# A change to a kernel

A Trainium2 kernel in raw Bass. Each change is traced through the code before it is run; then its result is given, and at the end why.

## The inputs

From the reference program:

~~~python
kernel_name = 'mk_adaln_attn_ffn_d1_seqx_r4_5e171e'
~~~

The reference program's inputs, by name, type and shape:

~~~text
x: float32 [64, 64, 512]
itok_B_1_198: int32 [64]
itok_Bx257_0_4111: int32 [64, 257]
itok_B_37_3939: int32 [64]
L0_cond_weights: float32 [200, 64, 64]
L0_attn_A_log: float32 [512, 16]
L0_attn_D: float32 [512]
L0_attn_x_proj_w: float32 [160, 512]
L0_attn_dt_proj_w: float32 [512, 128]
L0_attn_dt_proj_b: float32 [512]
L0_cond2_Wq: float32 [512, 512]
L0_cond2_Wk: float32 [256, 512]
L0_cond2_Wv: float32 [256, 512]
L0_cond2_Wo: float32 [512, 512]
L0_cond2_q_norm_scale: float32 [64]
L0_cond2_k_norm_scale: float32 [64]
L0_cond2_k_blocks: float32 [4112, 4, 16, 64]
L0_cond2_v_blocks: float32 [4112, 4, 16, 64]
L0_ffn_w_r: float32 [512]
L0_ffn_b_r: float32 []
L0_ffn_w1: float32 [512, 2048]
L0_ffn_b1: float32 [2048]
L0_ffn_w2: float32 [2048, 512]
L0_ffn_b2: float32 [512]
~~~

## The kernel

This version passes the check below. Parts that the changes do not touch are left out, as marked.

~~~python
from contextlib import ExitStack
import numpy as np
import concourse.bass as bass
from concourse import mybir
F32 = mybir.dt.float32
I32 = mybir.dt.int32
ALU = mybir.AluOpType
ACT = mybir.ActivationFunctionType
AX = mybir.AxisListType
P = 128
B, T, D = 64, 64, 512
NTOK = B * T
NCH = D // P
# ... lines 14 to 17 left out
NG = NTOK // GRP
# ... lines 19 to 37 left out
NHALF = 4 * D // SUB
NROUTE = D // P
# ... lines 40 to 44 left out
DF = 4 * D
# ... lines 46 to 53 left out
def wait(eng, sem, value):
    if value > 0:
        eng.wait_ge(sem, value)
# ... lines 57 to 71 left out
def scan_block(nc, A, S, W, out):
    with ExitStack() as ctx:
        def sb(name, shape, dt=F32):
            return ctx.enter_context(nc.sbuf_tensor(name, shape, dt))
        def sem(name):
            return ctx.enter_context(nc.semaphore(name))
# ... lines 78 to 90 left out
        w_dt = sb("w_dt", [P, D])
# ... lines 92 to 100 left out
        x1_rows = sb("x1_rows", [P, 2, D])
        f_wo, f_w1 = sb("f_wo", [P, NCH, P]), sb("f_w1", [P, NCH, SUB])
        f_out, r_out, w_r = sb("f_out", [P, SUB]), sb("r_out", [P, P]), sb("w_r", [P, NCH])
        x_pair = [sb(f"x_pair{i}", [P, D]) for i in range(2)]
# ... lines 105 to 220 left out
        class Parts:
            def __init__(self, t, q):
# ... lines 223 to 233 left out
                self.second = ([], [2, 3], [4, 5])[s] if s < 3 else [s + 3] if s <= NG - 4 else []
# ... lines 235 to 244 left out
        def _(sp):
# ... lines 246 to 263 left out
            def load_bc(t, q):
# ... lines 265 to 268 left out
                sp.dma_start(bc[p][:, 8 * hf:8 * hf + 8, :, :].rearrange("p n b t -> p (n b t)"),
                             S["bc"][bass.ds(2 * t + q // 2 + 1, 1), 16 * hf:16 * hf + 16, :]
                             .rearrange("o r t -> (o r t)").partition_broadcast(P)).then_inc(ld_bc[p][hf], 16)
            def load_xt(t, q):
                p = (q // 2 + 1) % 2
                wait(sp, pe_res, NCH * (2 * t + q // 2))
                sp.dma_start(xt[p][:], A["x_tp"][:, :, bass.ds((2 * t + q // 2 + 1) * SUB, SUB)]).then_inc(ld_xt[p], 16)
# ... lines 276 to 292 left out
            def quarter(t, h, q, parts):
# ... lines 294 to 317 left out
                if parts.fourth:
# ... lines 319 to 323 left out
                    sp.dma_start(S["q"][bass.ds(g * GRP, GRP), :], qg[p][:]).then_inc(st_q[p], 16)
                    if s < 4 * NT:
                        wait(sp, pool_k, 5 * (g + 1))
                        sp.dma_start(S["kv_new"][bass.ds(g * GRP, GRP), :], kvg[p][:]).then_inc(st_kv[p], 16)
# ... lines 328 to 380 left out
        def _(pool):
            def weights(g, p):
                wait(pool, wpair_ok, 2 * g - 2)
                pool.tensor_copy(w_now[p][:], w_idx[:, bass.ds(g, 1)]).then_inc(wnow_ok, 1)
                wait(pool, wnow_ok, g + 1)
                pool.indirect_dma_start(w_rows[p][:], None, A["w_cond"],
                                        bass.IndirectOffsetOnAxis(ap=w_now[p][:, :], axis=0)
                                        ).then_inc(ld_w[p], 16)
            def rms(g, p, stored):
# ... lines 390 to 394 left out
                pool.tensor_tensor(n_r2[:], n_r3[:], three_half[:], ALU.add).then_inc(pool_nt, 1)
# ... lines 396 to 398 left out
                pool.tensor_tensor(qg[p][:, D:QW], n_r2[:, G:G + H], n_r0[:, G:G + H], ALU.mult).then_inc(pool_qr, 1)
            def step(g):
                pool.wait_ge(act_sp, 2 * (g + 1))
                to = delta[g // 4 % 2][:, :, GRP * (g % 4):GRP * (g % 4) + GRP]
                pool.tensor_tensor(to, to, sp_a[g % 2][:], ALU.add).then_inc(pool_dl, 1)
            def first_step(g, hf):
                pool.wait_ge((act_sph, act_sp)[hf], 2 * (g + 1))
                to = delta[0][:, 2 * hf:2 * hf + 2, GRP * g:GRP * g + GRP]
                pool.tensor_tensor(to, to, sp_a[g][:, 2 * hf:2 * hf + 2, :], ALU.add
                                   ).then_inc((pool_dh, pool_dl)[hf], 1)
            def key_tables(g):
                wait(pool, pool_k, 5 * g)
                for out, table, i in ((k_cos, cos, 0), (k_sin, sin, 1)):
                    pool.tensor_tensor(
                        out[:].rearrange("p (a f) -> p a f", a=2),
                        table[:, bass.ds(g * HALF, HALF)].unsqueeze(1).to_broadcast([P, 2, HALF]),
                        one_ks[:, i, :].rearrange("p (a f) -> p a f", a=2), ALU.mult).then_inc(pool_kt, 1)
            def keys(g, p):
# ... lines 417 to 431 left out
                pool.tensor_tensor(kvg[p][:, 0:G * HD].rearrange("p (g d) -> p g d", g=G), k_n[:], k_rot[:],
                                   ALU.add).then_inc(pool_k, 1)
            def gather_first(n):
# ... lines 435 to 444 left out
                pool.indirect_dma_start(kv_tile(kv_at, b)[:, c, :], None, A["kv_rows"],
                                        bass.IndirectOffsetOnAxis(ap=idx_old[:, c, b:b + 1], axis=0)
                                        ).then_inc(ld_old[b], 16)
            def quarter(t, h, q, parts):
                s = 4 * t + q
                for k in range(8):
# ... lines 451 to 469 left out
                    if k == (2 if len(parts.second) > 1 else 4):
                        for g in parts.second[:1]:
                            step(g)
                    if k == 5:
                        for g in parts.second[1:]:
# ... lines 475 to 490 left out
            def gather_first_new(b):
# ... lines 492 to 494 left out
                for c in range(NKC):
                    pool.indirect_dma_start(kv_tile(kv_at, b)[:, c, :], None, S["kv_new"],
                                            bass.IndirectOffsetOnAxis(ap=idx_new[:, c, b:b + 1], axis=0),
# ... lines 498 to 504 left out
            for i, (lo, n, rows) in enumerate(((0, NSLOT, A["table_win"]), (NSLOT, NWC, A["table_own"]))):
                pool.indirect_dma_start(found_i[:, lo:lo + n], None, rows,
                                        bass.IndirectOffsetOnAxis(ap=found_at[:, i:i + 1], axis=0)
# ... lines 508 to 522 left out
        def _(act):
# ... lines 524 to 547 left out
            def add_bias(g):
                i, at = place(g)
                before = g // 2 - 3
                act.wait_ge(pe_z, g + 1)
                wait(act, pool_dl, g - 1)
                wait(act, dve_du, 2 * before)
                wait(act, act_exp, 16 * before)
                for c in range(NCH):
                    z = project_bank(g)[:, GRP * c:GRP * c + GRP]
                    nc.scalar.activation(delta[i][:, c, at], z, ACT.Relu, bias=dt_bias[:, c:c + 1])
                    za = nc.scalar.activation(sp_a[g % 2][:, c, :], z, ACT.Abs, bias=dt_bias[:, c:c + 1])
                za.then_inc(act_z, 1)
# ... lines 560 to 583 left out
            def quarter(t, h, q, parts):
# ... lines 585 to 625 left out
                def take_q():
# ... lines 627 to 630 left out
                    nc.scalar.copy(qg[p][:, 0:D], pro).then_inc(act_q, 1)
# ... lines 632 to 674 left out
                for k in range(8):
# ... lines 676 to 682 left out
                    if k == 0:
                        for g in parts.first[:1]:
                            weight_blocks(g)
                        for g in parts.second[:1]:
# ... lines 687 to 689 left out
                    if k == 1:
                        for g in parts.second[1:]:
                            add_bias(g)
# ... lines 693 to 703 left out
                    if k == 3:
                        for g in parts.second[:1]:
# ... lines 706 to 710 left out
                    if k == 4:
                        for g in parts.first[:1]:
                            take_x(g)
                        for g in parts.second[1:]:
# ... lines 715 to 724 left out
                    if k == 5:
                        for g in parts.first[:1]:
                            add_bias(g)
# ... lines 728 to 743 left out
            def take_last(n):
# ... lines 745 to 758 left out
                else:
                    act.wait_ge(st_q[p], 16 * (g // 2))
                    nc.scalar.copy(qg[p][:, 0:D], last_bank[n]).then_inc(act_lc, 1)
# ... lines 762 to 782 left out
            for g in range(2):
                add_bias(g)
# ... lines 785 to 789 left out
        def _(dve):
# ... lines 791 to 797 left out
            nc.vector.tensor_scalar(w_idx[:], cond_f, 64.0, part, ALU.mult, ALU.add).then_inc(at_ok, 1)
# ... lines 799 to 809 left out
            v.tensor_tensor(found_at[:, 1:2], q_blk[:, 0:1], own_at, ALU.add).then_inc(at_ok, 1)
            chained(v.tensor_scalar(first, lens_f, -float(WINDOW - 1), 0.0, ALU.add, ALU.max))
# ... lines 812 to 815 left out
            v.tensor_tensor(found_at[:, 0:1], first[:, 0:1], win_at, ALU.add).then_inc(at_ok, 1)
            chained(v.scalar_tensor_tensor(rest, q_blk, -float(BLOCK), lens_f, ALU.mult, ALU.add))
            chained(v.tensor_scalar(tau, tau0, rest[:, 0:1], None, ALU.subtract))
            chained(v.scalar_tensor_tensor(mask_at[:], first, float(BLOCK), lens_f, ALU.mult, ALU.subtract))
            chained(v.tensor_scalar(mask_at[:], mask_at[:], WINDOW / 2 - 0.5, None, ALU.add))
            assert count[0] == C_AT
            def covered():
# ... lines 823 to 825 left out
                chained(v.tensor_scalar(token, tau, tok0[:, 0:1], None, ALU.add))
            def compare_ids():
                dve.wait_ge(c_pe, 1)
                v.tensor_scalar(idx_old[:], row_blk, float(BLOCK), off_in[0:KC, 0:1], ALU.mult, ALU.add
# ... lines 830 to 852 left out
            def last_writers():
# ... lines 854 to 856 left out
                v.scalar_tensor_tensor(idx_new[:].rearrange("p c b -> p (c b)"), winner, -1.0, far, ALU.add, ALU.add
                                       ).then_inc(idx_ok, 1)
            def angles():
                link(nc.vector.tensor_scalar(pos_f[:], len_f, part, None, ALU.add))
# ... lines 861 to 863 left out
                link(nc.vector.tensor_scalar(turns, ang, float(1 / (2 * np.pi)), MAGIC, ALU.mult, ALU.add))
                link(nc.vector.tensor_scalar(turns, turns, MAGIC, None, ALU.subtract))
            def remainders():
                link(nc.vector.scalar_tensor_tensor(rem, turns, -TWO_PI[0], ang, ALU.mult, ALU.add))
                link(nc.vector.scalar_tensor_tensor(rem, turns, -TWO_PI[1], rem, ALU.mult, ALU.add))
                link(nc.vector.scalar_tensor_tensor(rem, turns, -TWO_PI[2], rem, ALU.mult, ALU.add))
                nc.vector.tensor_scalar(rem, rem, 3.1415925, -3.1415925, ALU.min, ALU.max).then_inc(c_sin, 1)
            def scales():
                nc.vector.tensor_scalar(one_ks[:, 0, :], k_scale[:, 0, :], 1.0, None, ALU.add)
                nc.vector.tensor_scalar(one_ks[:, 1, 0:HALF], k_scale[:, 1, 0:HALF], -1.0, -1.0, ALU.mult, ALU.add)
                link(nc.vector.tensor_scalar(one_ks[:, 1, HALF:HD], k_scale[:, 1, HALF:HD], 1.0, None, ALU.add))
# ... lines 875 to 901 left out
            def last_groups():
                for n, (g, i) in enumerate(LAST):
                    p, w = g % 2, G if i else H
                    raw = last_raw[n] if i else qg[p][:, 0:D]
# ... lines 906 to 920 left out
                    if not i:
                        v.scalar_tensor_tensor(qg[p][:, D:QW], r3, 1.5, r0, ALU.add, ALU.mult).then_inc(dve_lk, 1)
                        continue
                    link(v.scalar_tensor_tensor(rs, r3, 1.5, r0, ALU.add, ALU.mult))
# ... lines 925 to 934 left out
                    v.tensor_tensor(k_to, k_in, k_by, ALU.add).then_inc(dve_lk, 1)
            def quarter(t, h, q, parts):
                s = 4 * t + q
                after = (t, h, q + 1) if q < 3 else (t + 1, 1 - h, 0)
                for k in range(8):
# ... lines 940 to 943 left out
                    if parts.scan:
# ... lines 945 to 948 left out
                        nc.vector.tensor_tensor_scan(states, decay[k % 2], states, 0.0, ALU.mult, ALU.add
# ... lines 950 to 972 left out
        def _(pe):
# ... lines 974 to 1032 left out
            def quarter(t, h, q, parts):
                s = 4 * t + q
                def project_qkv(j, i):
# ... lines 1036 to 1045 left out
                    mm = nc.tensor.matmul(pro, x1[b][:, j, at:at + GRP], w_qkv[:, j, D * i:D * i + D],
# ... lines 1047 to 1055 left out
                def last_start(j):
# ... lines 1057 to 1061 left out
                    nc.tensor.matmul(last_bank[1], x1[1][:, j, at:at + GRP], w_qkv[:, j, D * i:D * i + D],
                                     start=(j == 0), stop=False)
                def last_groups():
                    pe.wait_ge(act_x1, NCH * 2 * NT)
                    for n in range(1, len(LAST)):
# ... lines 1067 to 1070 left out
                        for j in range(NCH - 1 if n == 1 else 0, NCH):
                            mm = nc.tensor.matmul(last_bank[n], x1[1][:, j, at:at + GRP], w_qkv[:, j, D * i:D * i + D],
# ... lines 1073 to 1134 left out
                                        at = SUB * b + P * g
                                        mm = nc.tensor.matmul(yc[g], u[h][:, c, at:at + P], diag_d[:, c, :],
                                                              start=False, stop=False, skip_group_check=True)
                                    mm.then_inc(pe_res, 1)
                                pe.wait_ge(pool_hc, e + 1)
                            for g in range(2):
                                mm = nc.tensor.matmul(yc[g], hid[:, e % RING, i, P * g:P * g + P], ident[:], start=False,
                                                      stop=(k % 4 == 3 and i == 3), is_transpose=True,
                                                      skip_group_check=True)
                    if parts.scan:
                        mm.then_inc(pe_hc, 1)
            pe.wait_ge(s_ident, 16)
            project_u(0)
            project_u(1)
            project_x(0)
            spread_own()
            project_x(1)
            project_dt(0)
            project_dt(1)
            spread_window()
            count_later()
            take_last()
            quarters(pe, quarter)
def attention_ffn_block(nc, A, S, W, out):
    LAST = NG - 1
    NTL = NG // 4
    NH = NF // 2
    with ExitStack() as ctx:
        def sb(name, shape, dt=F32):
            return ctx.enter_context(nc.sbuf_tensor(name, shape, dt))
        def sem(name):
            return ctx.enter_context(nc.semaphore(name))
        psum = ctx.enter_context(nc.psum_tensor("attn_psum", [P, 8, 512], F32))
        k_bank = psum[:, 0, 0:NKEY]
        q_bank = psum[:, 0, :]
        score = [psum[:, 1 + i, 0:NKEY] for i in range(2)]
        o_bank = psum[:, 4, :].rearrange("p (c t) -> p c t", c=4)
        a_bank = psum[:, 5, :]
        ident = W["ident"]
        w_or = sb("w_or", [P, D])
        b_r = sb("b_r", [P, 1])
        one_qs = sb("one_qs", [P, 2, HD])
        q_scale, dist, q_in, rope = early_tiles(W["early"])
        own = sb("own", [P, P])
        before = sb("before", [P, P])
        slot_no = sb("slot_no", [P, 1])
        at = 3 * HD + QW
        slot_own, tok_no = W["early"][1][:, at:at + P], W["early"][1][:, at + P:at + 2 * P]
        mask_at, idx_old, idx_new = W["mask_at"], W["idx_old"], W["idx_new"]
        kv = [kv_tile(W["kv_at"], i) for i in range(NKV)]
        q_n = sb("q_n", [P, H, HD])
        q_rot = sb("q_rot", [P, H, HD])
        at = NKEY + QW + HD
        q_cos = W["early"][0][:, at:at + HD]
        q_sin = sb("q_sin", [P, HD])
        q_t = [sb(f"q_t{i}", [P, 2, 2, 2, T]) for i in range(2)]
        k_t = [sb(f"k_t{i}", [P, 2, NKEY]) for i in range(2)]
        mask = [sb(f"mask{i}", [P, NKEY]) for i in range(2)]
        prob = [sb(f"prob{i}", [P, NKEY]) for i in range(4)]
        p_t = [sb(f"p_t{i}", [KC, NKC, P]) for i in range(2)]
        ntop = [sb(f"ntop{i}", [P, 1]) for i in range(4)]
        total = [sb(f"total{i}", [P, 1]) for i in range(4)]
        share = [sb(f"share{i}", [P, 1]) for i in range(4)]
        o_t = sb("o_t", [P, 4, P])
        a_sb = sb("a_sb", [P, D])
        r_junk = sb("r_junk", [P, D])
        r_s = sb("r_s", [P, 1])
        r_tok = sb("r_tok", [P, 1])
        r_idx = [sb(f"r_idx{i}", [P, 1], I32) for i in range(4)]
        r_own, r_gt, r_eq, r_rank = (sb(n, [P, 1]) for n in ("r_own", "r_gt", "r_eq", "r_rank"))
        keep_t = [sb(f"keep_t{i}", [P, P]) for i in range(2)]
        x_rows = [sb(f"x_rows{i}", [P, D]) for i in range(2)]
        w1, w2 = W["w1"], W["w2"]
        at = 3 * HD + QW + 2 * P
        b1, b1_half = W["early"][1][:, at:at + NF], W["early"][1][:, at + NF:at + 2 * NF]
        b2 = sb("b2", [P, D])
        xs_in = sb("xs_in", [P, NCH, FT])
# ... lines 1212 to 1218 stand in the diff
        early_half_ok = sem("early_half")
        ld_old, ld_q, ld_kv = W["ld_old"], W["ld_q"], W["ld_kv"]
        st_a = [sem(f"st_a{i}") for i in range(2)]
        ld_xg = [sem(f"ld_xg{i}") for i in range(2)]
        pe_kq, pe_sc, pe_pt, pe_pv = sem("pe_kq"), sem("pe_sc"), sem("pe_pt"), sem("pe_pv")
        pe_a, pe_row, pe_rank, pe_xt = sem("pe_a"), sem("pe_row"), sem("pe_rank"), sem("pe_xt")
        act_kq = sem("act_kq")
        act_far, act_e, act_pt = sem("act_far"), sem("act_e"), sem("act_pt")
        act_o, act_a, act_xt = sem("act_o"), sem("act_a"), sem("act_xt")
# ... lines 1228 to 1234 stand in the diff
        dve_in, dve_hid, dve_y = sem("dve_in"), sem("dve_hid"), sem("dve_y")
        NC, NLATE = 3, 9
        block = ctx.enter_context(nc.Block())
        class Parts:
            def __init__(self, m):
                self.own = m is None or m <= LAST
                self.nxt = m is None or m < LAST
                self.load = m is None or m + 2 <= LAST
                self.prev = m is None or 1 <= m <= LAST + 1
                self.prev2 = m is None or 2 <= m <= LAST + 2
                self.first = m is None or 4 <= m < 4 * NTL + 4
                self.second = m is None or 8 <= m
        def pairs(eng, pair):
            for m in range(NG + 7):
                pair(m, m // 4, m % 4, Parts(m))
        def unit(u):
            return u // 4, u // 2 % 2, u % 2
        def kq_use(m, b, gp):
            return 5 * m + (0, 2, 3, 4)[2 * b + gp]
        def first_pairs(m):
            return isinstance(m, int) and m < 5
        def p_bank(m, u):
            at = 6 if first_pairs(m) and u % 2 else 3
            return psum[0:KC, at, 0:NKC * P]
        def last_tile(t):
            return isinstance(t, int) and t == NTL - 1
        def h_bank(t, s):
            return psum[:, 1 if last_tile(t) and s % 2 else 6, :]
        def y_bank(t, tt):
            return psum[:, 2 if last_tile(t) and tt else 7, :]
        @block.sync
        def _(sp):
            def load_q(m, h):
                wait(sp, dve_q, 3 * (m - 2) + 1)
                sp.dma_start(q_in[h][:], S["q"][bass.ds(m * GRP, GRP), :]).then_inc(ld_q[h], 16)
                sp.dma_start(rope[h][:, 0, :], S["cos"][:, bass.ds(m * HALF, HALF)]).then_inc(ld_q[h], 16)
                sp.dma_start(rope[h][:, 1, :], S["sin"][:, bass.ds(m * HALF, HALF)]).then_inc(ld_q[h], 16)
            def store_a(m, j):
                wait(sp, act_a, m + 1)
                sp.dma_start(S["a"][P * m:P * m + P, :], a_sb[:]).then_inc(st_a[j % 2], 16)
            def load_w1(n):
                sp.dma_start(w1[:, n, :], S["w1"][:, n, :]).then_inc(ld_w1, 16)
            def pair(m, i, j, parts):
                h = j % 2
                if parts.load:
                    load_q(m + 2, h)
                if isinstance(m, int) and 1 <= m < 2 * NCH:
                    n, c = NF // NCH, m - NCH
                    sp.wait_ge(pe_sc, 8 * m + 2)
                    if m < NCH:
                        load_w1(m)
                    for c in ((), (0,), (1,), (2, 3))[max(c, 0)]:
                        sp.dma_start(W["w2"][:, n * c:n * c + n, :], A["w2"][:, n * c:n * c + n, :]).then_inc(s_w, 16)
                if parts.prev:
                    store_a(m - 1, (j - 1) % 4)
            for dst, src in ((own, A["own"]), (before, A["before"]), (slot_no, A["slot_no"]),
                             (b1, A["b1"]), (slot_own, A["slot_own"]), (tok_no, A["tok_no"])):
                sp.dma_start(dst[:], src).then_inc(s_late, 16)
            sp.dma_start(b_r[:], A["b_r"].partition_broadcast(P)).then_inc(s_late, 16)
            sp.dma_start(b2[:], A["b2"].partition_broadcast(P)).then_inc(s_late, 16)
            sp.dma_start(w_or[:], S["w_or"][0].partition_broadcast(P)).then_inc(s_late, 16)
            load_w1(0)
            pairs(sp, pair)
            for k in range(2):
                sp.wait_ge(st_a[k], 16 * NG // 2)
        @block.gpsimd
        def _(pool):
            def gather_old(b, s):
                wait(pool, pe_pv, 4 * (b + 1 - NKV))
                for c in range(NKC):
                    pool.indirect_dma_start(kv[s][:, c, :], None, A["kv_rows"],
                                            bass.IndirectOffsetOnAxis(ap=idx_old[:, c, b:b + 1], axis=0)
                                            ).then_inc(ld_old[s], 16)
            def gather_new(i, s):
                wait(pool, ld_old[s], 16 * NKC * (i + 1))
                for c in range(NKC):
                    pool.indirect_dma_start(kv[s][:, c, :], None, S["kv_new"],
                                            bass.IndirectOffsetOnAxis(ap=idx_new[:, c, NKV * i + s:NKV * i + s + 1], axis=0),
                                            bounds_check=NTOK - 1, oob_is_err=False).then_inc(ld_kv[s], 16)
            def gather(i, s):
                gather_old(NKV * i + s, s)
                if s:
                    gather_new(i, s - 1)
                else:
                    gather_new(i - 1, NKV - 1)
            def gather_rows(t, tt):
                wait(pool, dve_keep, 2 * (4 * t + 2 * tt + 2))
                for h in range(2):
                    wait(pool, st_a[h], 16 * (2 * t + tt + 1))
                wait(pool, pe_xt, 2 * t + tt - 1)
# ... lines 1325 to 1335 stand in the diff
                        gather_rows(i - 1, 0)
                    if i == 1 and s == 7:
                        gather_rows(0, 1)
                    if s == 1 and i > 2:
# ... lines 1340 to 1346 stand in the diff
                    gather_old(s + NKV1 - NKV2, s + NKV1 - NKV2)
            eight(1)
# ... lines 1349 to 1363 stand in the diff
            def take_q(m, h):
                act.wait_ge(pe_kq, 5 * m + 2)
                wait(act, pe_sc, 8 * (m - 1))
                for gp in range(2):
                    mv = nc.scalar.copy(
                        q_t[h][:, gp, :, :, :].rearrange("p b j t -> p j b t"),
                        q_bank[:, 2 * P * gp:2 * P * gp + 2 * P].rearrange("p (j b t) -> p j b t", j=2, b=2))
                mv.then_inc(act_kq, 1)
            def take_k(m, b, gp):
                act.wait_ge(pe_kq, kq_use(m, b, gp) + 1)
                wait(act, pe_sc, 8 * m - 6 + 4 * b + 2 * gp)
                nc.scalar.copy(k_t[b][:, gp, :], k_bank).then_inc(act_kq, 1)
            def distance(m, b):
                wait(act, dve_sm, 8 * m - 4 + 4 * b)
                nc.scalar.activation(mask[b][:], dist[:], ACT.Square, bias=mask_at[:, bass.ds(2 * m + b + 1, 1)]
                                     ).then_inc(act_far, 1)
            def exps(m, u):
                act.wait_ge(dve_sm, 8 * m + u + 1)
                nc.scalar.activation(prob[u % 4][:], prob[u % 4][:], ACT.Exp, bias=ntop[u % 4][:], scale=-1.0,
                                     accum_out=total[u % 4][:]).then_inc(act_e, 1)
            def take_p(m, u):
                act.wait_ge(pe_pt, 8 * m + u + 1)
                wait(act, pe_pv, 8 * m + u - 1)
                nc.scalar.copy(p_t[u % 2][:].rearrange("p c t -> p (c t)"), p_bank(m, u)).then_inc(act_pt, 1)
            def take_x(t, tt):
                act.wait_ge(pe_xt, 2 * t + tt + 1)
                wait(act, pe_h, NH * t)
                nc.scalar.copy(xs_in[:, :, P * tt:P * tt + P], psum[:, 6, :].rearrange("p (c t) -> p c t", c=NCH)
                               ).then_inc(act_xt, 1)
            def take_o(m):
                act.wait_ge(pe_pv, 8 * m + 8)
                wait(act, pe_a, m)
                nc.scalar.copy(o_t[:], o_bank).then_inc(act_o, 1)
            def take_a(m, i, h):
                act.wait_ge(pe_a, m + 1)
                wait(act, st_a[1 - h], 16 * i)
                wait(act, dve_s, m)
                nc.scalar.copy(a_sb[:], a_bank).then_inc(act_a, 1)
            def gelu_in(t, s):
                k, p = NH * t + s, s % 2
                if isinstance(t, int) and t == s == 0:
                    act.wait_ge(s_late, 16 * NLATE)
                    nc.scalar.mul(b1_half[:], b1[:], 0.5).then_inc(early_half_ok, 1)
                    act.wait_ge(early_half_ok, 1)
                act.wait_ge(pe_h, k + 1)
                wait(act, dve_hid, k - 1)
                for i in range(2):
                    f, bank = 2 * s + i, h_bank(t, s)[:, FT * i:FT * i + FT]
                    nc.scalar.activation(xh[p][:, i, :], bank, ACT.Identity, scale=0.5, bias=b1_half[:, f:f + 1])
                    sq = nc.scalar.activation(th[p][:, i, :], bank, ACT.Square, bias=b1[:, f:f + 1])
                sq.then_inc(act_h, 1)
            def gelu_tanh(t, s):
                act.wait_ge(dve_in, NH * t + s + 1)
                nc.scalar.activation(th[s % 2][:], th[s % 2][:], ACT.Tanh, scale=2.0 * GELU_S * GELU_C).then_inc(act_th, 1)
            def pair(m, i, j, parts):
                h = j % 2
                for w in range(4):
                    s = 4 * (j - 2) + w
                    if w < 2 and parts.own:
                        take_k(m, 1, w)
                    if w == 2 and parts.nxt:
                        take_q(m + 1, 1 - h)
                    if w == 3 and parts.nxt:
                        take_k(m + 1, 0, 1)
                    for x in range(2):
                        if w < 3 and parts.own:
                            exps(m, 2 * w + 2 + x)
                        if w == 3 and parts.nxt:
                            exps(m + 1, x)
                    if w == 0 and parts.first and j in (1, 2):
                        take_x(i - 1, j - 1)
                    if parts.first and s > 0:
                        gelu_tanh(i - 1, s - 1)
                    if parts.second and j == 0 and w == 0:
                        gelu_tanh(i - 2, NH - 1)
                    if w == 1 and parts.nxt:
                        take_k(m + 1, 0, 0)
                    if w in (1, 2) and parts.nxt:
# ... lines 1442 to 1463 left out
        def _(dve):
            dve.wait_ge(s_c, 16 * NC)
            v = nc.vector
            v.tensor_scalar(one_qs[:, 0, :], q_scale[:, 0, :], 1.0, None, ALU.add).then_inc(scale_ok, 1)
            v.tensor_scalar(one_qs[:, 1, 0:HALF], q_scale[:, 1, 0:HALF], -1.0, -1.0, ALU.mult, ALU.add
                            ).then_inc(scale_ok, 1)
            v.tensor_scalar(one_qs[:, 1, HALF:HD], q_scale[:, 1, HALF:HD], 1.0, None, ALU.add).then_inc(scale_ok, 1)
            dve.wait_ge(scale_ok, 3)
            def scale_queries(m, i, h):
                wait(dve, dve_q, 3 * m)
                dve.wait_ge(ld_q[h], 48 * (i + 1))
                for out_, j in ((q_cos, 0), (q_sin, 1)):
                    v.tensor_tensor(out_[:].rearrange("p (a f) -> p a f", a=2),
                                    rope[h][:, j:j + 1, :].to_broadcast([P, 2, HALF]),
                                    one_qs[:, j, :].rearrange("p (a f) -> p a f", a=2), ALU.mult).then_inc(dve_qt, 1)
                v.tensor_tensor(q_n[:], q_in[h][:, 0:D].rearrange("p (h d) -> p h d", h=H),
                                q_in[h][:, D:QW].unsqueeze(2).to_broadcast([P, H, HD]), ALU.mult).then_inc(dve_q, 1)
            def cross_queries(m):
                dve.wait_ge(dve_q, 3 * m + 1)
                dve.wait_ge(dve_qt, 2 * m + 2)
                wait(dve, pe_kq, 5 * m - 3)
                for j in range(2):
                    v.tensor_tensor(q_rot[:, :, HALF * j:HALF * j + HALF],
                                    q_n[:, :, HALF * (1 - j):HALF * (1 - j) + HALF],
                                    q_sin[:, HALF * j:HALF * j + HALF].unsqueeze(1)
                                    .to_broadcast([P, H, HALF]), ALU.mult).then_inc(dve_qc, 1)
            def straight_queries(m):
                dve.wait_ge(dve_qc, 2 * m + 2)
                v.tensor_tensor(q_n[:], q_n[:], q_cos[:].unsqueeze(1).to_broadcast([P, H, HD]), ALU.mult
                                ).then_inc(dve_q, 1)
            def add_queries(m):
                dve.wait_ge(dve_q, 3 * m + 2)
                v.tensor_tensor(q_rot[:], q_rot[:], q_n[:], ALU.add).then_inc(dve_q, 1)
            def masks(m, b):
                dve.wait_ge(act_far, 2 * m + b + 1)
                v.tensor_scalar(mask[b][:], mask[b][:], float(WINDOW // 2) ** 2, NEG, ALU.is_gt, ALU.mult
                                ).then_inc(dve_mask, 1)
            def maxima(m, u):
                b = u // 4
                wait(dve, pe_pt, 8 * m + u - 3)
                dve.wait_ge(dve_mask, 2 * m + b + 1)
                wait(dve, pe_sc, 8 * m + u + 1)
                v.tensor_tensor_reduce(prob[u % 4][:], score[u % 2], mask[b][:], -SCALE, -NEG, ALU.add, ALU.min,
                                       ntop[u % 4][:]).then_inc(dve_sm, 1)
            def norms(m, u):
                dve.wait_ge(act_e, 8 * m + u + 1)
                v.reciprocal(share[u % 4][:], total[u % 4][:]).then_inc(dve_sh, 1)
                dve.wait_ge(dve_sh, 8 * m + u + 1)
                v.tensor_scalar(prob[u % 4][:], prob[u % 4][:], share[u % 4][:], None, ALU.mult).then_inc(dve_p, 1)
            def router_score(m):
                if isinstance(m, int) and m == 0:
                    dve.wait_ge(s_late, 16 * NLATE)
                dve.wait_ge(act_a, m + 1)
                wait(dve, pe_row, m)
                v.tensor_tensor_reduce(r_junk[:], a_sb[:], w_or[:], 1.0, 0.0, ALU.mult, ALU.add, r_s[:]
                                       ).then_inc(dve_rc, 1)
                dve.wait_ge(dve_rc, 4 * m + 1)
                v.tensor_tensor(r_s[:], r_s[:], b_r[:], ALU.add).then_inc(dve_s, 1)
            def router_rank(m):
                row = a_bank[:, 0:P]
                dve.wait_ge(pe_row, m + 1)
                v.tensor_tensor_reduce(r_junk[:, 0:P], row, ident[:], 1.0, 0.0, ALU.mult, ALU.add, r_own[:]
                                       ).then_inc(dve_rc, 1)
                dve.wait_ge(dve_rc, 4 * m + 2)
                v.scalar_tensor_tensor(r_junk[:, P:2 * P], row, r_own[:], own[:], ALU.is_gt, ALU.mult,
                                       accum_out=r_gt[:]).then_inc(dve_rc, 1)
                v.scalar_tensor_tensor(r_junk[:, 2 * P:3 * P], row, r_own[:], before[:], ALU.is_equal, ALU.mult,
                                       accum_out=r_eq[:]).then_inc(dve_rc, 1)
                dve.wait_ge(dve_rc, 4 * m + 4)
                v.tensor_tensor(r_rank[:], r_gt[:], r_eq[:], ALU.add).then_inc(dve_rank, 1)
            def router_keep(m, i, j):
                h = j % 2
                rows = slice(64 * h, 64 * h + 64)
                dve.wait_ge(pe_rank, m + 1)
                v.scalar_tensor_tensor(keep_t[h][rows, :], a_bank[rows, P:2 * P], slot_no[rows, :], slot_own[rows, :],
                                       ALU.is_equal, ALU.mult).then_inc(dve_keep, 1)
                dve.wait_ge(dve_keep, 2 * m + 1)
                v.tensor_tensor_reduce(r_junk[rows, 3 * P:4 * P], keep_t[h][rows, :], tok_no[rows, :], 1.0, 0.0,
                                       ALU.mult, ALU.add, r_tok[rows, :]).then_inc(dve_tok, 1)
                dve.wait_ge(dve_tok, m + 1)
                n = 2 * i + j // 2
                wait(dve, st_y, 16 * (n - 3))
                v.tensor_scalar(r_idx[n % 4][rows, :], r_tok[rows, :], float(2 * P * n), None, ALU.add
                                ).then_inc(dve_keep, 1)
            def gelu_inner(t, s):
                dve.wait_ge(act_h, NH * t + s + 1)
                v.scalar_tensor_tensor(th[s % 2][:], th[s % 2][:], 1.0 / GELU_C, xh[s % 2][:], ALU.add, ALU.mult
                                       ).then_inc(dve_in, 1)
            def gelu_out(t, s):
                dve.wait_ge(act_th, NH * t + s + 1)
                wait(dve, pe_y, 2 * t)
                v.scalar_tensor_tensor(ffn_hid[:, 2 * s:2 * s + 2, :], th[s % 2][:], 1.0, xh[s % 2][:], ALU.add, ALU.mult
# ... lines 1556 to 1564 stand in the diff
                    s = 4 * (j - 2) + w
                    if parts.own:
                        norms(m, 2 * w)
                        norms(m, 2 * w + 1)
                    for x in range(2):
                        if w < 3 and parts.own:
                            maxima(m, 2 * w + 2 + x)
                        if w == 3 and parts.nxt:
                            maxima(m + 1, x)
                    late = None
                    if parts.first and s > 0:
                        late = (i - 1, s - 1)
                    if parts.second and j == 0 and w == 0:
# ... lines 1578 to 1583 stand in the diff
                    if parts.nxt:
                        if w == 0:
                            scale_queries(m + 1, 2 * i + j // 2 + h, 1 - h)
                        if w == 1:
                            cross_queries(m + 1)
                            straight_queries(m + 1)
                            add_queries(m + 1)
                        if w in (2, 3):
                            masks(m + 1, w - 2)
                    if parts.prev:
                        if w == 3:
                            router_score(m - 1)
                    if parts.prev2:
                        if w == 0:
                            router_rank(m - 2)
                        if w == 1:
                            router_keep(m - 2, i if j > 1 else i - 1, (j - 2) % 4)
                    if late:
                        gelu_out(*late)
            scale_queries(0, 0, 0)
            cross_queries(0)
            straight_queries(0)
            add_queries(0)
            masks(0, 0)
            masks(0, 1)
            maxima(0, 0)
            maxima(0, 1)
            pairs(dve, pair)
        @block.tensor
        def _(pe):
            pe.wait_ge(s_c, 16 * NC)
            def turn_q(m, h):
                pe.wait_ge(dve_q, 3 * (m + 1))
                wait(pe, act_kq, 5 * m + 1)
                qv = q_rot[:].rearrange("p h d -> p (h d)")
                for c in range(4):
                    mm = nc.tensor.transpose(q_bank[:, P * c:P * c + P], qv[:, P * c:P * c + P], ident[:])
                mm.then_inc(pe_kq, 1)
            def turn_k(m, i, j, b, gp):
                s = 2 * j + b
                if gp == 0:
                    pe.wait_ge(ld_kv[s], 16 * NKC * (i + 1))
                wait(pe, act_kq, kq_use(m, b, gp))
                for c in range(NKC):
                    mm = nc.tensor.transpose(k_bank[:, KC * c:KC * c + KC],
                                             kv[s][:, c, P * gp:P * gp + P], ident[0:KC, 0:KC])
                mm.then_inc(pe_kq, 1)
            def scores(m, h, u):
                b, gp, gq = unit(u)
                rows = slice(64 * gq, 64 * gq + 64)
                pe.wait_ge(act_kq, kq_use(m, b, gp) + 2 if b == gp == 0 else kq_use(m, b, gp) + 1)
                wait(pe, dve_sm, 8 * m + u - 1)
                nc.tensor.matmul(score[u % 2], q_t[h][rows, gp, b, :, :].rearrange("p j t -> p (j t)"),
                                 k_t[b][rows, gp, :], start=True, stop=True).then_inc(pe_sc, 1)
            def turn_p(m, u):
                pe.wait_ge(dve_p, 8 * m + u + 1)
                wait(pe, act_pt, 8 * m + u - (1 if first_pairs(m) else 0))
                for c in range(NKC):
                    mm = nc.tensor.transpose(p_bank(m, u)[:, P * c:P * c + P], prob[u % 4][:, KC * c:KC * c + KC], ident[:])
                mm.then_inc(pe_pt, 1)
            def values(m, j, w):
                b, gp = w // 2, w % 2
                if w == 0:
                    wait(pe, act_o, m)
                for c in range(NKC):
                    for gq in range(2):
                        u, g = 2 * w + gq, 2 * gp + gq
                        if c == 0:
                            pe.wait_ge(act_pt, 8 * m + u + 1)
                        mm = nc.tensor.matmul(o_bank[64 * gq:64 * gq + 64, 2 * gp:2 * gp + 2, T * b:T * b + T],
                                              kv[2 * j + b][:, c, G * HD + HD * g:G * HD + HD * g + HD],
                                              p_t[u % 2][:, c, :].rearrange("p (j t) -> p j t", j=2),
                                              start=(c == 0), stop=(c == NKC - 1))
                        if c == NKC - 1:
                            mm.then_inc(pe_pv, 1)
            def turn_o(m):
                pe.wait_ge(act_o, m + 1)
# ... lines 1661 to 1671 left out
            def turn_x(t, tt):
                pe.wait_ge(ld_xg[tt], 16 * (t + 1))
                wait(pe, act_h, NH * t)
                if isinstance(t, int) and t == tt == 0:
                    pe.wait_ge(act_pt, 8 * 5)
                if tt:
                    wait(pe, act_xt, 2 * t + 1)
                for c in range(NCH):
                    mm = nc.tensor.transpose(psum[:, 6, P * c:P * c + P], x_rows[tt][:, P * c:P * c + P], ident[:])
# ... lines 1681 to 1698 left out
            def ffn_second(t, tt, w, part):
                if w == 0 and part == 0:
                    if t == tt == 0:
                        pe.wait_ge(s_w, 16 * NCH)
                    if tt == 0:
                        wait(pe, dve_y, 2 * t)
                    elif not last_tile(t):
                        pe.wait_ge(dve_y, 2 * t + 1)
                if tt == 0:
                    pe.wait_ge(dve_hid, NH * t + 2 * w + part + 1)
                for f in (4 * w + 2 * part, 4 * w + 2 * part + 1):
                    mm = nc.tensor.matmul(y_bank(t, tt), ffn_hid[:, f, P * tt:P * tt + P], w2[:, f, :],
# ... lines 1711 to 1713 left out
            def pair(m, i, j, parts):
                h = j % 2
                for w in range(4):
# ... lines 1717 to 1734 left out
                    if parts.second and j < 2:
# ... lines 1736 to 1748 left out
                    if parts.second and j < 2:
# ... lines 1750 to 1758 left out
def program(nc, A, out):
# ... lines 1760 to 1766 left out
    S["w_or"] = nc.dram_tensor("w_or_scratch", [1, D], F32).ap()
    S["win"] = nc.dram_tensor("win_scratch", [NSLOT, B], F32).ap()
    S["wid"] = nc.dram_tensor("wid_scratch", [NWC, P], F32).ap()
    S["a"] = nc.dram_tensor("a_scratch", [NTOK, D], F32).ap()
    with ExitStack() as ctx:
# ... lines 1772 to 1784 left out
        W["w2"] = ctx.enter_context(nc.sbuf_tensor("w2", [P, NF, D], F32))
        attention_ffn_block(nc, A, S, W, out)
def layouts(inp):
# ... lines 1788 to 1790 left out
    a["x_pairs"] = f(x.reshape(NG, P, D))
# ... lines 1792 to 1794 left out
    by_half = [np.repeat(v.reshape(NG, 2).T, T, axis=0) for v in (lens, cond)]
    a["ints"] = f(np.concatenate([np.arange(P, dtype=np.int32)[:, None] % T, by_half[1], by_half[0],
                                  np.tile(lens, 2)[:, None], np.tile(lens, (P, 1))], axis=1).astype(np.int32))
# ... lines 1798 to 1801 left out
    wx = np.concatenate([wx[:P], wx[P:].reshape(2, NST, D).transpose(1, 0, 2).reshape(2 * NST, D)])
    a["w_x"] = f(wx.T.reshape(NCH, P, 160).transpose(1, 0, 2))
    a["w_dt"] = f(inp["L0_attn_dt_proj_w"].T)
    wq = inp["L0_cond2_Wq"].reshape(2, 2, 2, HD, D).transpose(0, 2, 1, 3, 4).reshape(D, D)
# ... lines 1806 to 1812 left out
    wo = inp["L0_cond2_Wo"].reshape(D, 2, 2, 2, HD).transpose(0, 1, 3, 2, 4)
    a["w_o"] = f(wo.reshape(NCH, P, D).transpose(1, 0, 2))
    kb = inp["L0_cond2_k_blocks"].transpose(0, 2, 1, 3).reshape(NROW, G * HD)
    vb = inp["L0_cond2_v_blocks"].transpose(0, 2, 1, 3).reshape(NROW, G * HD)
    a["kv_rows"] = f(np.concatenate([kb, vb], axis=1))
    table = inp["itok_Bx257_0_4111"]
    a["table_win"] = f(np.stack([table[:, i:i + NWIN] for i in range(NSLOT)], axis=2).reshape(B * NWIN, NSLOT))
    padded = np.pad(table, ((0, 0), (0, NWS)))
    own = [np.stack([padded[:, h + 2 * c:h + 2 * c + NBLK] for c in range(NWC)], axis=2) for h in range(2)]
# ... lines 1822 to 1825 left out
    a["w2"] = f(inp["L0_ffn_w2"].reshape(NF, P, D).transpose(1, 0, 2))
    a["b1"] = f(inp["L0_ffn_b1"].reshape(NF, P).T)
    a["b2"] = f(inp["L0_ffn_b2"])
# ... lines 1829 to 1843 left out
    a["sheet"] = f(np.concatenate([np.asarray(v, np.float32).reshape(P, -1) for v in sheet], axis=1))
    return a
def kernel(**inputs):
# ... lines 1847 to 1852 left out
    out = nc.dram_tensor("out_t", (NTOK, D), F32, kind="ExternalOutput").ap()
    program(nc, aps, out)
    r = _run(nc, [{f"in_{n}": v for n, v in arrays.items()}], core_ids=[0])
    return np.ascontiguousarray(r.results[0]["out_t"].reshape(B, T, D))
~~~

## The check

Each version is built for the chip and then run in the instruction-level simulator with its race detector on. The run must end, and the outputs must be finite and agree with the reference within bounds. A version can fail by a data race, a semaphore race, a deadlock, NaN or inf, wrong values, a read of memory that it has not written, or a refusal by the build. The simulator fills memory that was never written with NaN and refuses most reads of bytes that still belong to an earlier tile. The race detector takes semaphore waits and drains, with what follows from them, as order. Queue order serves between TensorE's matmuls and transposes, except in the row-tile case below; on another engine it does not order a compute instruction's write after an earlier compute instruction's read, whatever the distance. It also counts as data races, when nothing orders them, two engines on one PSUM bank and 32-partition quadrant, reads included; two matmuls from different row tiles of one tiling mode into one bank and quadrant; and two Pool instructions in which different Q7 cores both read or both write the same 16 partitions, the cores being counted from each operand's start partition. A wait on an engine's compute instruction covers its earlier compute instructions. Most reads of SBUF or PSUM bytes last written under another tensor's name are refused, padding included.

## Change 1, to the kernel above

~~~diff
--- before.py
+++ after.py
@@ -1212,7 +1212,7 @@
         xh = [sb(f"xh{i}", [P, 2, FT]) for i in range(2)]
         th = [sb(f"th{i}", [P, 2, FT]) for i in range(2)]
         ffn_hid = sb("ffn_hid", [P, NF, FT])
-        y_sb = sb("y_sb", [P, D])
+        sum_rows = [sb(f"sum_rows{i}", [P, D]) for i in range(2)]
         s_c, s_late = W["a_const"], sem("a_late")
         s_w, ld_w1 = sem("s_w_ffn"), sem("ld_w1")
         scale_ok = sem("scale_ok")
@@ -1228,8 +1228,9 @@
         dve_qc, dve_qt, dve_q, dve_mask = sem("dve_qc"), sem("dve_qt"), sem("dve_q"), sem("dve_mask")
         dve_sm, dve_sh, dve_p = sem("dve_sm"), sem("dve_sh"), sem("dve_p")
         dve_rc, dve_s, dve_rank, dve_keep = sem("dve_rc"), sem("dve_s"), sem("dve_rank"), sem("dve_keep")
-        dve_tok = sem("dve_tok")
-        st_y = sem("st_y")
+        dve_tok, dve_xs = sem("dve_tok"), sem("dve_xs")
+        ld_xs = [sem(f"ld_xs{i}") for i in range(2)]
+        st_y = [sem(f"st_y{i}") for i in range(2)]
         pe_h, pe_y = sem("pe_h"), sem("pe2_y")
         act_h, act_th = sem("act_h"), sem("act_th")
         dve_in, dve_hid, dve_y = sem("dve_in"), sem("dve_hid"), sem("dve_y")
@@ -1325,11 +1326,17 @@
                 pool.indirect_dma_start(x_rows[tt][:], None, S["a"][0:2 * P * (2 * t + tt + 1), :],
                                         bass.IndirectOffsetOnAxis(ap=r_idx[(2 * t + tt) % 4][:, 0:1], axis=0)
                                         ).then_inc(ld_xg[tt], 16)
-            def add_rows(t, tt):
+            def gather_sums(t, tt):
+                n = 2 * t + tt
+                wait(pool, st_y[tt], 16 * t)
+                pool.indirect_dma_start(sum_rows[tt][:], None, out,
+                                        bass.IndirectOffsetOnAxis(ap=r_idx[n % 4][:, 0:1], axis=0)
+                                        ).then_inc(ld_xs[tt], 16)
+            def put_rows(t, tt):
                 n = 2 * t + tt
                 pool.wait_ge(dve_y, n + 1)
-                pool.indirect_dma_start(out, bass.IndirectOffsetOnAxis(ap=r_idx[n % 4][:, 0:1], axis=0), y_sb[:], None,
-                                        compute_op=ALU.add).then_inc(st_y, 16)
+                pool.indirect_dma_start(out, bass.IndirectOffsetOnAxis(ap=r_idx[n % 4][:, 0:1], axis=0),
+                                        sum_rows[tt][:], None).then_inc(st_y[tt], 16)
             def eight(i):
                 for s in range(NKV):
                     if s == (3 if i == 1 else 5):
@@ -1340,7 +1347,9 @@
                         gather_rows(i - 2, 1)
                     gather(i, s)
                     if i > 2 and s in (1, 3):
-                        add_rows(i - 3, s // 2)
+                        put_rows(i - 3, s // 2)
+                    if i > 1 and s in (5, 7):
+                        gather_sums(i - 2, s // 2 - 2)
             for s in range(NKV2, NKV - 1):
                 gather_new(0, s)
                 if s + NKV1 - NKV2 < NKV:
@@ -1349,16 +1358,21 @@
             for i in range(2, B // NKV):
                 eight(i)
             gather_new(B // NKV - 1, NKV - 1)
-            add_rows(NTL - 3, 0)
+            put_rows(NTL - 3, 0)
             gather_rows(NTL - 2, 1)
-            add_rows(NTL - 3, 1)
+            put_rows(NTL - 3, 1)
+            for tt in range(2):
+                gather_sums(NTL - 2, tt)
             gather_rows(NTL - 1, 0)
-            add_rows(NTL - 2, 0)
+            put_rows(NTL - 2, 0)
             gather_rows(NTL - 1, 1)
-            add_rows(NTL - 2, 1)
-            add_rows(NTL - 1, 0)
-            add_rows(NTL - 1, 1)
-            pool.wait_ge(st_y, 16 * 2 * NTL)
+            put_rows(NTL - 2, 1)
+            for tt in range(2):
+                gather_sums(NTL - 1, tt)
+            for tt in range(2):
+                put_rows(NTL - 1, tt)
+            for tt in range(2):
+                pool.wait_ge(st_y[tt], 16 * NTL)
         @block.scalar
         def _(act):
             def take_q(m, h):
@@ -1542,7 +1556,7 @@
                                        ALU.mult, ALU.add, r_tok[rows, :]).then_inc(dve_tok, 1)
                 dve.wait_ge(dve_tok, m + 1)
                 n = 2 * i + j // 2
-                wait(dve, st_y, 16 * (n - 3))
+                wait(dve, st_y[n % 2], 16 * (n // 2 - 1))
                 v.tensor_scalar(r_idx[n % 4][rows, :], r_tok[rows, :], float(2 * P * n), None, ALU.add
                                 ).then_inc(dve_keep, 1)
             def gelu_inner(t, s):
@@ -1556,9 +1570,12 @@
                                        ).then_inc(dve_hid, 1)
             def take_y(t, tt):
                 n = 2 * t + tt
+                dve.wait_ge(dve_xs, n + 1)
                 dve.wait_ge(pe_y, n + 1)
-                wait(dve, st_y, 16 * n)
-                v.tensor_tensor(y_sb[:], y_bank(t, tt), b2[:], ALU.add).then_inc(dve_y, 1)
+                v.tensor_tensor(sum_rows[tt][:], y_bank(t, tt), sum_rows[tt][:], ALU.add).then_inc(dve_y, 1)
+            def add_bias(t, tt):
+                dve.wait_ge(ld_xs[tt], 16 * (t + 1))
+                v.tensor_tensor(sum_rows[tt][:], sum_rows[tt][:], b2[:], ALU.add).then_inc(dve_xs, 1)
             def pair(m, i, j, parts):
                 h = j % 2
                 for w in range(4):
@@ -1578,6 +1595,8 @@
                         late = (i - 2, NH - 1)
                     if late:
                         gelu_inner(*late)
+                    if parts.second and j in (0, 1) and w == 2:
+                        add_bias(i - 2, j)
                     if parts.second and j in (1, 2):
                         if w == 0:
                             take_y(i - 2, j - 1)
~~~

### Trace

1. The diff, hunk by hunk.
- Hunk 1: `y_sb` is replaced by two SBUF tiles `sum_rows[0..1]`, each [P, D] fp32.
- Hunk 2: new semaphores `dve_xs` and `ld_xs[0..1]`; `st_y` becomes a pair.
- Hunk 3: Pool's `add_rows` (accumulating scatter) becomes `gather_sums` (rows of `out` into `sum_rows[tt]`) and `put_rows` (plain scatter back), both indexed by `r_idx[n % 4]`.
- Hunk 4: `eight(i)` calls `put_rows(i-3, ·)` at s = 1, 3 and `gather_sums(i-2, ·)` at s = 5, 7.
- Hunk 5: the same calls in the tail; final waits `st_y[tt] >= 16*NTL`.
- Hunk 6: `router_keep` waits on `st_y[n % 2]` at `16*(n//2 - 1)`.
- Hunk 7: `take_y` adds `y_bank` into `sum_rows[tt]` after `dve_xs`; a new DVE `add_bias`.
- Hunk 8: `add_bias(i-2, j)` at j in (0, 1), w == 2.

2. Constants. `x_pairs` is `x.reshape(NG, P, D)`, so NG = 32 and NTL = 8. `turn_k` uses `s = 2*j + b`, so NKV = 8 and `eight` runs i = 1..7. `s // 2 - 2` gives 0 for s = 5 and 1 for s = 7. The gathers cover t = 0..5 in `eight(2..7)` and t = 6, 7 in the tail. The puts cover t = 0..4 in `eight(3..7)` and t = 5, 6, 7 in the tail. Each `st_y[tt]` gets 8 increments of 16, which is 128 = `16*NTL`. On DVE, `parts.second` is `8 <= m` with m up to 38. `add_bias` runs at m = 8+4t and 9+4t, the last at 36 and 37. `take_y` runs at m = 9+4t and 10+4t, the last at 37 and 38. All counts agree.

3. The chain on `sum_rows[tt]`. The gather increments `ld_xs[tt]`; `add_bias` waits `16*(t+1)` and increments `dve_xs`. `take_y` waits `dve_xs >= n+1` and increments `dve_y`. `put_rows` waits `dve_y >= n+1`; the next gather waits `st_y[tt] >= 16*t`, which is put (t-1, tt) complete. The DVE order is add_bias(t,0) at j=0 w=2, take_y(t,0) at j=1 w=0, add_bias(t,1) at j=1 w=2, take_y(t,1) at j=2 w=0, so `dve_xs` counts in n order. Each DMA semaphore has one transfer in flight, because gather t+1 follows put t, which follows the DVE wait on gather t. This closes the two-DMAs-on-one-semaphore hazard of the Trainium skill, "DMA: Bandwidth & Descriptors". `b2` is covered by DVE's earlier `s_late` wait in `router_score(0)`.

4. Is `r_idx[n % 4]` written before `gather_sums` reads it? `gather_rows(t, tt)` waits `dve_keep >= 2*(4t+2tt+2)`, which covers both halves of n = 2t+tt. The wait must stand earlier on the Pool queue.
- n = 0: `gather_rows(0,0)` is in `eight(1)` at s = 3, and `gather_sums(0,0)` in `eight(2)` at s = 5.
- n = 1: `gather_rows(0,1)` is in `eight(1)` at s = 7, before `gather_sums(0,1)` in `eight(2)`.
- Middle, `eight(5)`: `gather_sums(3,0)` follows `gather_rows(3,0)` of `eight(4)`, and `gather_sums(3,1)` at s = 7 follows `gather_rows(3,1)` at s = 1.
- Tail: `gather_rows(6,1)` and `gather_rows(7,1)` each precede their pair of gathers.
One line under `if s == (3 if i == 1 else 5):` is not printed; it can only narrow which i call `gather_rows(i - 1, 0)`.

5. Is `r_idx[n % 4]` overwritten too early? The write for n must follow the readers of n-4. The new wait is `st_y[n%2] >= 16*(n//2 - 1)`. For n = 4 it is `st_y[0] >= 16`, put (0,0), which is n = 0. For n = 9 it is `st_y[1] >= 48`, put (2,1), which is n = 5. For n = 15 it is `st_y[1] >= 96`, put (5,1), which is n = 11. That put follows the gather of the same n by step 3. It also follows `gather_rows` of that n through `ld_xg`, PE and `pe_y`. The slot is free in every case.

6. DRAM `out`, readers against writers. The gather's source is the whole `out`. The actual rows differ per n: `r_tok + 2*P*n`, a block of 256 rows, provided `tok_no` stays below 256, which the slice `0:2*P*(2t+tt+1)` in `gather_rows` implies. Is a put of the other parity still in flight? `gather_sums(t,0)` waits only for put (t-1,0), while put (t-1,1) was issued earlier with no wait by Pool on `st_y[1]`. For t = 1, put (0,1) writes rows 256..511 and the gather reads rows 512..767, so the bytes are disjoint. Put (t,0) against gather (t,1) is likewise disjoint. The tail issues `put_rows(7,0)` and `put_rows(7,1)` back to back, to blocks 14 and 15. If the detector takes an indirect operand as the whole tensor, tail pairs such as `put_rows(7,0)` and `put_rows(7,1)` are unordered; the Trainium skill does not say. The old code serialised every scatter through `wait(dve, st_y, 16*n)`, so it gives no evidence. On actual bytes there is no conflict.

7. Does `out` hold data before the gather? The old scatter added into `out`, and a passing finite result requires `scan_block` to have written those rows. Those stores are left out. The gather reads the same rows under the same name `out` at an earlier point inside the second block, and nothing else printed in that block writes `out`. The value is (out + b2) + y against out + (y + b2), a rounding difference only. Ranks are made unique by `r_gt + r_eq`, so each slot names one token and the scatter indices do not repeat.

8. Deadlock. `add_bias(t,0)` at m = 4t+8 needs `gather_sums(t,0)` in `eight(t+2)` at s = 5. With i = t+2, m = 4i. The Pool waits before that point include the following.
- `gather_old(8i+s)` waits `pe_pv >= 4*(8i+s-7)`; at s = 5 that is 32i-8 = 8*(4i-1), pair 4i-2 complete. At s = 7 it is 32i, pair 4i-1 complete, and `add_bias(t,1)` stands at m = 4i+1.
- `gather_rows(i-1,0)` at s = 5 waits for `router_keep` of pair 4i-3, run at m = 4i-1, w = 1; for `st_a` of pairs up to 4i-3; and for `pe_xt >= 2i-3`, which is `turn_x(i-2,0)`, done by about m = 4i-3.
- `put_rows(i-3,1)` waits for take_y at m = 4i-2.
All lie before m = 4i, w = 2. In the tail, `gather_sums(6,·)` follows put (5,1), which needs m = 30, and `gather_rows(6,1)`, which needs keep 27 at m = 29; the need is at m = 32. `gather_sums(7,0)` follows put (6,1), take_y at m = 34, and `gather_rows(7,1)`, keep 31 at m = 33; the need is at m = 36. `router_keep` for n = 4 at m = 10 needs put (0,0) in `eight(3)` at s = 1, after take_y at m = 9 and `pe_pv >= 72`, pair 8; that was the old requirement too. No cycle forms.

9. Legality and space. `take_y` has one PSUM input and one SBUF input. `add_bias` has two SBUF inputs, both from partition 0. Its DVE neighbours touch other tiles, and `dve_y` still releases `y_bank` to PE. SBUF grows by 2048 bytes per partition. The total cannot be formed from the printed lines; w1 and w2 take 64 KiB of it. Four semaphores are added net.

10. Weighing. Counts, slot reuse and wait order all close on printed lines. The riskiest new access is the gather's overwrite of `sum_rows[tt]`, closed by `wait(pool, st_y[tt], 16 * t)`. The remaining risks are a whole-tensor view of `out` by the detector and the extra 2 KiB of SBUF, neither shown to fail. The forecast is a pass.

Verdict before the run: it passes the check (chance of passing: 70 in 100).

### Result

The version passed the check. It also gave the right result on a Trainium2 chip.

## Why change 1 passed

A near version failed with a semaphore race:

~~~text
SemaphoreRace: Pool (I-13558) waits for semaphore $241 st_y >= 176, which can be met by Pool (I-13544) (incremented it to 176) and also by Pool (I-13555) (incremented it to 192): on hardware the wait may pass after either.
~~~

From that version to this one:

~~~diff
--- before.py
+++ after.py
@@ -1231,5 +1231,5 @@
         dve_tok, dve_xs = sem("dve_tok"), sem("dve_xs")
         ld_xs = [sem(f"ld_xs{i}") for i in range(2)]
-        st_y = sem("st_y")
+        st_y = [sem(f"st_y{i}") for i in range(2)]
         pe_h, pe_y = sem("pe_h"), sem("pe2_y")
         act_h, act_th = sem("act_h"), sem("act_th")
@@ -1329,5 +1329,5 @@
             def gather_sums(t, tt):
                 n = 2 * t + tt
-                wait(pool, st_y, 16 * (n - 1))
+                wait(pool, st_y[tt], 16 * t)
                 pool.indirect_dma_start(sum_rows[tt][:], None, out,
                                         bass.IndirectOffsetOnAxis(ap=r_idx[n % 4][:, 0:1], axis=0)
@@ -1337,5 +1337,5 @@
                 pool.wait_ge(dve_y, n + 1)
                 pool.indirect_dma_start(out, bass.IndirectOffsetOnAxis(ap=r_idx[n % 4][:, 0:1], axis=0),
-                                        sum_rows[tt][:], None).then_inc(st_y, 16)
+                                        sum_rows[tt][:], None).then_inc(st_y[tt], 16)
             def eight(i):
                 for s in range(NKV):
@@ -1372,5 +1372,6 @@
             for tt in range(2):
                 put_rows(NTL - 1, tt)
-            pool.wait_ge(st_y, 16 * 2 * NTL)
+            for tt in range(2):
+                pool.wait_ge(st_y[tt], 16 * NTL)
         @block.scalar
         def _(act):
@@ -1556,5 +1557,5 @@
                 dve.wait_ge(dve_tok, m + 1)
                 n = 2 * i + j // 2
-                wait(dve, st_y, 16 * (n - 3))
+                wait(dve, st_y[n % 2], 16 * (n // 2 - 1))
                 v.tensor_scalar(r_idx[n % 4][rows, :], r_tok[rows, :], float(2 * P * n), None, ALU.add
                                 ).then_inc(dve_keep, 1)
~~~

Dropping `y_sb` removed `wait(dve, st_y, 16 * n)` from `take_y`, the wait that kept one scatter in flight per `st_y`. With two `sum_rows` buffers two scatters can overlap, unordered, while a wait counts only the earlier one, so here each buffer gets its own semaphore: `st_y = [sem(f"st_y{i}") for i in range(2)]`.

The near version kept one `st_y` and waited `16 * (n - 1)` in `gather_sums`. The message's 176 gives n = 12, likely `gather_sums(NTL - 2, 0)`. It needs scatter n = 10, the eleventh (176). The tail has by then also issued `put_rows(NTL - 3, 1)`, n = 11, the twelfth (192), with no completion wait between them, so its increments can fill the count while `sum_rows[0]` is still being read. The rule comes from the message and from the Trainium skill, "DMA: Bandwidth & Descriptors": one semaphore per in-flight slot.

In the passing version `wait(pool, st_y[tt], 16 * t)` gives `st_y[0] >= 96` for t = 6. Only puts (0,0) to (5,0) can supply it, since put (6,0) waits on `dve_y`, which follows this gather through `ld_xs[0]` and `dve_xs`. Likewise `wait(dve, st_y[n % 2], 16 * (n // 2 - 1))` names put n - 4 alone: put n - 2 of that parity needs a later `take_y` on the same queue.

The trace in hindsight. Step 3 decided it: one transfer in flight per `st_y[tt]` and `ld_xs[tt]`, the very hazard the near version met; step 5 closed `r_idx` reuse. A sentence in step 4 is false: it says that a line under `if s == (3 if i == 1 else 5):` is not printed. The diff's old line 1335 is that `if`, and the listing goes on at line 1336 with its body, `gather_rows(i - 1, 0)`, so no condition is missing and the step's order stands as traced. Step 6 left open whether the detector takes an indirect operand as all of `out`; the pass shows no race was reported there. Step 9's space doubt is settled by the build. Step 7 inferred the left-out `scan_block` stores into `out`; step 2 inferred NKV = 8, on which step 8 rests.

To carry over. When a change removes the wait that serialised a stream of DMAs and gives the stream two buffers, check for every wait on their completion semaphore which transfers can be in flight at that point. An increment that a wait does not count races when it is ordered neither after the wait nor after the increments that the wait counts. Where that can happen, give each buffer its own semaphore and recount each wait value per buffer, in the tail as well as in the loop.
